# A change to a kernel

A Trainium2 kernel in Tile for eight cores. Each change is traced through the code before it is run; then its result is given, and at the end why.

## The inputs

From the reference program:

~~~python
kernel_name = 'mk_macaron_d2_jaxref_r8_523bbe'
~~~

The reference program's inputs, by name, type and shape, before any split over the cores:

~~~text
L0_attn_x: bfloat16 [2, 1024, 256]
L0_attn_w_qkv: bfloat16 [768, 256]
L0_attn_w_proj: bfloat16 [256, 256]
L0_ffn_w_fc: bfloat16 [640, 256]
L0_ffn_w_proj: bfloat16 [256, 640]
L1_attn_wq: bfloat16 [256, 256]
L1_attn_wk: bfloat16 [256, 64]
L1_attn_wv: bfloat16 [256, 64]
L1_attn_wo: bfloat16 [256, 256]
L1_ffn_w1: bfloat16 [1024, 256]
L1_ffn_b1: bfloat16 [1024]
L1_ffn_w2: bfloat16 [256, 1024]
L1_ffn_b2: bfloat16 [256]
~~~

## The kernel

This version passes the check below. Lines that stand in the diff are not repeated here, as marked.

~~~python
import concourse.bass as bass
from concourse import mybir
F32 = mybir.dt.float32
BF = mybir.dt.bfloat16
I32 = mybir.dt.int32
ALU = mybir.AluOpType
ACT = mybir.ActivationFunctionType
AX = mybir.AxisListType
def input_shard_spec():
    return {}
def kernel(tc, ins, outs):
    nc = tc.nc
    out = outs[0]
    with (
        tc.sbuf_pool(name="const", bufs=1) as cpool,
        tc.sbuf_pool(name="work", bufs=2) as wpool,
        tc.psum_pool(name="psum", bufs=1) as pp,
    ):
        Kernel(tc, nc, ins, out, cpool, wpool, pp).run()
class Kernel:
    def __init__(self, tc, nc, ins, out, cpool, wpool, pp):
        self.tc, self.nc, self.ins, self.out = tc, nc, ins, out
        self.c, self.w, self.pp = cpool, wpool, pp
    def ct(self, shape, dt, name):
        return self.c.tile(shape, dt, name=name)
    def wt(self, shape, dt, name, bufs=2):
        return self.w.tile(shape, dt, name=name, tag=name, bufs=bufs)
# ... lines 28 to 38 stand in the diff
        self.prep_ffn0()
        xa = [self.ffn0(self.x1[t], f"xa{t}") for t in range(2)]
        self.prep_l0attn()
        yT = self.ct([128, 2, 16, 2, 8], BF, "yT")
        for t in range(2):
            self.attn0(t, xa[t], yT)
        xb = [self.ffn0(self.x2[t], f"xb{t}") for t in range(2)]
        self.prep_l0proj()
        self.prep_ffn1()
        self.prep_l1attn()
        x = []
        for t in range(2):
            x2 = self.l0_proj(t, yT, xb[t])
# ... lines 52 to 62 stand in the diff
        x = ins["L0_attn_x"]
        def load(eng, name, key, shape, n=None):
            t = self.ct(shape, BF, name)
            src = ins[key] if n is None else ins[key].rearrange("(n p) d -> p n d", p=128)
            eng.dma_start(out=t[:], in_=src)
            return t
        sy, sc, g = nc.sync, nc.scalar, nc.gpsimd
        self.wfc = load(sy, "wfc", "L0_ffn_w_fc", [128, 5, 256], 5)
        self.wpr = load(sc, "wpr", "L0_ffn_w_proj", [128, 2, 640], 2)
        self.warm = self.ct([128, 1], F32, "warm")
        nc.vector.memset(self.warm[:], 0.0)
        nc.scalar.activation(out=self.warm[:], in_=self.warm[:], func=ACT.Exp)
        pid = sy.partition_id()
        b, cc = pid // 4, pid % 4
        xf = x.flatten_outer_dims()
        x1 = self.ct([128, 2, 256], BF, "x1")
        sy.dma_start(out=x1[:], in_=xf[bass.ds(pid * 256, 256), :].rearrange("(t p) d -> p t d", p=128))
        self.wqkv = load(sy, "wqkv", "L0_attn_w_qkv", [128, 6, 256], 6)
        xv = x.rearrange("b (i c t) d -> b c i t d", c=4, t=16)
        x2 = self.ct([128, 2, 256], BF, "x2")
        for t in range(2):
            src = xv[bass.ds(b, 1), bass.ds(cc, 1), t * 8 : (t + 1) * 8]
            sy.dma_start(out=x2[:, t, :], in_=src[0, 0])
        self.x1 = [x1[:, t, :] for t in range(2)]
        self.x2 = [x2[:, t, :] for t in range(2)]
        self.w1 = load(sy, "w1", "L1_ffn_w1", [128, 8, 256], 8)
        self.w2 = load(sy, "w2", "L1_ffn_w2", [128, 2, 1024], 2)
        self.wp0 = load(sy, "wp0", "L0_attn_w_proj", [128, 2, 256], 2)
        self.b1 = self.ct([128, 1024], BF, "b1")
        self.b2 = self.ct([128, 256], BF, "b2")
        nc.vector.memset(self.b1[:], 0.0)
        nc.vector.memset(self.b2[:], 0.0)
        sy.dma_start(out=self.b1[0:1, :], in_=ins["L1_ffn_b1"].unsqueeze(0))
        sy.dma_start(out=self.b2[0:1, :], in_=ins["L1_ffn_b2"].unsqueeze(0))
# ... lines 97 to 106 stand in the diff
        io = lambda name, shape, pat, base=0, cm=0, dt=F32: self._iota(name, shape, pat, base, cm, dt)
        pi = io("pi", [128, 1], [[0, 1]], 0, 1, I32)
        def icol(name, s1, op0, s2=None, op1=None):
            a = self.ct([128, 1], I32, name + "_i")
            if op1 is None:
                v.tensor_scalar(out=a[:], in0=pi[:], scalar1=s1, scalar2=None, op0=op0)
            else:
                v.tensor_scalar(out=a[:], in0=pi[:], scalar1=s1, scalar2=s2, op0=op0, op1=op1)
            f = self.ct([128, 1], F32, name)
            v.tensor_copy(out=f[:], in_=a[:])
# ... lines 117 to 122 stand in the diff
        pd16 = icol("pd16", 4, ALU.logical_shift_right)
        p16s = icol("p16s", 16, ALU.bitwise_and, 2, ALU.logical_shift_left)
        tq = self.ct([128, 1], F32, "tq")
        v.tensor_tensor(out=tq[:], in0=p15[:], in1=p16s[:], op=ALU.add)
        def eq(name, shape, pat, col, dt=BF, scale=None):
            r = io(name + "_r", shape, pat)
            o = self.ct(shape, dt, name)
            v.tensor_scalar(out=o[:], in0=r[:], scalar1=col[:, 0:1], scalar2=None, op0=ALU.is_equal)
            return o
        self.ident = eq("ident", [128, 128], [[1, 128]], pf)
        self.maskA = eq("maskA", [128, 16], [[1, 16]], p15, F32)
# ... lines 134 to 139 stand in the diff
            return o
        self.mlK, self.mlQ, self.onesK = colmask("mlK", 8), colmask("mlQ", 16), colmask("onesK", 24)
        wr = io("wr", [128, 224], [[16, 7], [64, 2], [1, 16]], -48)
        pidv = nc.vector.partition_id()
        cc = pidv % 4
        self.negm = self.ct([128, 128], BF, "negm")
        v.tensor_scalar(out=self.negm[:], in0=wr[:, bass.ds(96 - cc * 32, 128)], scalar1=tq[:, 0:1], scalar2=-1e30, op0=ALU.is_gt, op1=ALU.mult)
        self.slot = (pidv // 4) * 4
        self.onesf = self.ct([128, 128], F32, "onesf")
        g.memset(self.onesf[:], 1.0)
        self.ones1 = self.ct([128, 128], BF, "ones1")
        g.memset(self.ones1[:], 1.0)
        self.nhalf = self.ct([128, 1], F32, "nhalf")
        g.memset(self.nhalf[:], -0.5)
    def _iota(self, name, shape, pat, base, cm, dt):
        t = self.ct(shape, dt, name)
        kw = {} if dt == I32 else {"allow_small_or_imprecise_dtypes": True}
        self.nc.gpsimd.iota(t[:], pattern=pat, base=base, channel_multiplier=cm, **kw)
        return t
    def absmean(self, w, n, eps, name, on_act):
        nc = self.nc
        s = self.ct([128, 1], F32, name + "_s")
        flat = w[:].rearrange("p a b -> p (a b)")
        if on_act:
            junk = self.wt([128, 640], BF, "junk", 1)
            tot = n // 128
            nch = -(-tot // 640)
            step = tot // nch
            s = self.ct([128, nch], F32, name + "_sc")
            for i in range(nch):
                nc.scalar.activation(out=junk[:, :step], in_=flat[:, i * step : (i + 1) * step], func=ACT.Abs, accum_out=s[:, i : i + 1])
        else:
            nc.vector.tensor_reduce(out=s[:], in_=flat, axis=AX.X, op=ALU.add, apply_absolute_value=True)
        ps = self.misc([128, 1])
        nch = s.shape[1]
        for i in range(nch):
            nc.tensor.matmul(ps[:], lhsT=self.onesf[:], rhs=s[:, i : i + 1], start=i == 0, stop=i == nch - 1)
        am = self.ct([128, 1], F32, name + "_am")
        nc.vector.tensor_scalar(out=am[:], in0=ps[:], scalar1=1.0 / n, scalar2=eps, op0=ALU.mult, op1=ALU.max)
        return am
    def ternary(self, w, am, k, name, on_pool=False):
        nc = self.nc
        shape = list(w.shape)
        thr = self.ct([128, 2], F32, name + "_thr")
        nc.vector.tensor_scalar(out=thr[:, 0:1], in0=am[:], scalar1=k, scalar2=None, op0=ALU.mult)
        nc.vector.tensor_scalar(out=thr[:, 1:2], in0=am[:], scalar1=-k, scalar2=None, op0=ALU.mult)
        n = shape[1] * shape[2]
        flat = w[:].rearrange("p a b -> p (a b)")
        eng = self.nc.gpsimd if on_pool else self.nc.vector
        step = 512 if n > 1280 else n
        for i in range(0, n, step):
            a = self.wt([128, step], BF, f"tern_a{step}", 1)
            b = self.wt([128, step], BF, f"tern_b{step}", 1)
            sl = flat[:, i : i + step]
            eng.tensor_scalar(out=a[:], in0=sl, scalar1=thr[:, 0:1], scalar2=None, op0=ALU.is_gt)
            eng.tensor_scalar(out=b[:], in0=sl, scalar1=thr[:, 1:2], scalar2=None, op0=ALU.is_lt)
            eng.tensor_tensor(out=sl, in0=a[:], in1=b[:], op=ALU.subtract)
    def transposed(self, w, name, copy=None):
        nc = self.nc
        A, B = w.shape[1], w.shape[2]
        o = self.ct([128, B // 128, A * 128], BF, name)
        ncol = A * 128
        for kt in range(B // 128):
            ps = self.big([128, A * 128], BF) if ncol > 1024 else self.st([128, A * 128], BF)
            for a in range(A):
                nc.tensor.transpose(ps[:, a * 128 : (a + 1) * 128], w[:, a, kt * 128 : (kt + 1) * 128], self.ident[:])
            (copy or nc.scalar.copy)(out=o[:, kt, :], in_=ps[:])
        return o
    def prep_ffn0(self):
        nc = self.nc
        am1 = self.absmean(self.wfc, 640 * 256, 1e-5, "fc", False)
        am2 = self.absmean(self.wpr, 640 * 256, 1e-5, "pr", True)
        self.ternary(self.wfc, am1, 0.7, "fc")
        self.wfcT = self.transposed(self.wfc, "wfcT")
        self.ternary(self.wpr, am2, 0.7, "pr")
        self.wprT = self.transposed(self.wpr, "wprT")
        self.c0 = self.ct([128, 1], F32, "c0")
        nc.vector.tensor_scalar(out=self.c0[:], in0=am1[:], scalar1=am1[:, 0:1], scalar2=0.5, op0=ALU.mult, op1=ALU.mult)
        nc.vector.tensor_scalar(out=self.c0[:], in0=self.c0[:], scalar1=am2[:, 0:1], scalar2=None, op0=ALU.mult)
    def prep_l0attn(self):
        self.wqkvT = self.transposed(self.wqkv, "wqkvT")
        self.wqrep = self.ct([128, 2, 16, 8, 16], BF, "wqrep")
        for kt in range(2):
            self.nc.vector.tensor_copy(
                out=self.wqrep[:, kt],
                in_=self.wqkvT[:, kt, 0:256].rearrange("p (i d) -> p i d", d=16).unsqueeze(2).broadcast_to([128, 16, 8, 16]),
            )
    def prep_l0proj(self):
        self.wp0T = self.transposed(self.wp0, "wp0T")
    def prep_ffn1(self):
        am1 = self.absmean(self.w1, 1024 * 256, 1e-8, "w1", True)
        am2 = self.absmean(self.w2, 1024 * 256, 1e-8, "w2", True)
        self.ternary(self.w1, am1, 0.5, "w1")
        self.ternary(self.w2, am2, 0.5, "w2")
        self.w1T = self.transposed(self.w1, "w1T")
        self.w2T = self.transposed(self.w2, "w2T")
    def prep_l1attn(self):
        nc = self.nc
        g = nc.gpsimd
        self.wqA = self.ct([128, 2, 2, 4, 4, 32], BF, "wqA")
        self.wkA = self.ct([128, 2, 2, 4, 32], BF, "wkA")
        g.memset(self.wqA[:], 0.0)
        g.memset(self.wkA[:], 0.0)
        for kt in range(2):
            for grp in range(2):
                src = self.wq[:, kt, grp * 128 : (grp + 1) * 128].rearrange("p (j h d) -> p h j d", j=4, h=4)
                srk = self.wk[:, kt, grp * 32 : (grp + 1) * 32].rearrange("p (j d) -> p j d", j=4)
                for rep in range(3):
                    g.tensor_copy(out=self.wqA[:, kt, grp, :, :, rep * 8 : rep * 8 + 8], in_=src)
                    g.tensor_copy(out=self.wkA[:, kt, grp, :, rep * 8 : rep * 8 + 8], in_=srk)
# ... lines 250 to 256 stand in the diff
        self.Mst = [self.ct([128, 4, 128], BF, f"Mst{i}") for i in range(4)]
# ... lines 258 to 264 stand in the diff
        nc.vector.bn_stats(out=st[:], in_=x)
        mv = self.wt([128, 2], F32, "bnmv")
        nc.vector.bn_aggr(out=mv[:], in_=st[:])
        return mv
    def rstd(self, mv, name="rs"):
        nc = self.nc
        rs = self.wt([128, 1], F32, name)
        ve = self.wt([128, 1], F32, name + "_v")
        nc.vector.tensor_scalar(out=ve[:], in0=mv[:, 1:2], scalar1=1e-5, scalar2=None, op0=ALU.add)
        nc.gpsimd.tensor_tensor(out=rs[:], in0=ve[:], in1=self.nhalf[:], op=ALU.pow)
        return rs
    def tr2(self, xn):
        nc = self.nc
        ps = self.misc([128, 2, 128], BF)
        for kt in range(2):
            nc.tensor.transpose(ps[:, kt, :], xn[:, kt * 128 : (kt + 1) * 128], self.ident[:])
        xnT = self.wt([128, 2, 128], BF, "xnT")
        nc.vector.tensor_copy(out=xnT[:], in_=ps[:])
        return xnT
    def ln_T(self, x):
        nc = self.nc
        mv = self.stats(x)
        rs = self.rstd(mv)
        xn = self.wt([128, 256], BF, "xn")
        nc.vector.tensor_scalar(out=xn[:], in0=x, scalar1=mv[:, 0:1], scalar2=rs[:, 0:1], op0=ALU.subtract, op1=ALU.mult)
        return self.tr2(xn)
    def center_T(self, x):
        nc = self.nc
        mv = self.stats(x)
        xn = self.wt([128, 256], BF, "xn")
        nc.vector.tensor_scalar(out=xn[:], in0=x, scalar1=mv[:, 0:1], scalar2=None, op0=ALU.subtract)
        xnT = self.tr2(xn)
        r2 = self.wt([128, 1], F32, "r2")
        nc.vector.tensor_scalar(out=r2[:], in0=mv[:, 1:2], scalar1=1e-5, scalar2=None, op0=ALU.add)
        nc.vector.reciprocal(out=r2[:], in_=r2[:])
        return xnT, mv, r2
    def ffn0(self, x, name):
        nc = self.nc
        xnT, mv, r2c = self.center_T(x)
        sc = self.wt([128, 1], F32, "ffsc")
        nc.vector.tensor_scalar(out=sc[:], in0=r2c[:], scalar1=self.c0[:, 0:1], scalar2=None, op0=ALU.mult)
        h = self.big([128, 5, 128])
        for n in range(5):
            for kt in range(2):
                nc.tensor.matmul(h[:, n, :], lhsT=self.wfcT[:, kt, n * 128 : (n + 1) * 128], rhs=xnT[:, kt, :], start=kt == 0, stop=kt == 1)
        r = self.wt([128, 5, 128], BF, "ffr")
        nc.scalar.activation(out=r[:], in_=h[:], func=ACT.Relu)
        r2 = self.wt([128, 5, 128], BF, "ffr2")
        nc.vector.tensor_tensor(out=r2[:], in0=r[:], in1=r[:], op=ALU.mult)
        y = self.pv([128, 256])
        for n in range(5):
            nc.tensor.matmul(y[:], lhsT=r2[:, n, :], rhs=self.wprT[:, n, :], start=n == 0, stop=n == 4)
        xo = self.ct([128, 256], F32, name)
# ... lines 318 to 325 stand in the diff
            for i in range(4):
                n = hf * 4 + i
                nc.tensor.matmul(h[:, i, :], lhsT=self.b1[:, n * 128 : (n + 1) * 128], rhs=self.ones1[:], start=True, stop=False)
# ... lines 329 to 335 stand in the diff
        xo = self.ct([128, 256], odt, name)
        nc.vector.scalar_tensor_tensor(out=xo[:], in0=y[:], scalar=0.5, in1=x, op0=ALU.mult, op1=ALU.add)
        return xo[:]
    def attn0(self, t, xa, yT):
        nc = self.nc
        xnT, mv, r2c = self.center_T(xa)
        rs = self.rstd(mv, "rs0")
        r2q = self.wt([128, 1], F32, "r2q")
        nc.vector.tensor_scalar(out=r2q[:], in0=r2c[:], scalar1=0.25, scalar2=None, op0=ALU.mult)
        W = self.wqkvT
        kps = self.st([128, 2, 128])
        for jt in range(2):
            for kt in range(2):
                nc.tensor.matmul(kps[:, jt, :], lhsT=W[:, kt, 256 + jt * 128 : 256 + (jt + 1) * 128], rhs=xnT[:, kt, :], start=kt == 0, stop=kt == 1)
        KTt = self.wt([128, 2, 128], BF, "a0k")
        nc.scalar.copy(out=KTt[:], in_=kps[:])
        vps = self.st([128, 256])
        for kt in range(2):
            nc.tensor.matmul(vps[:], lhsT=xnT[:, kt, :], rhs=W[:, kt, 512:768], start=kt == 0, stop=kt == 1)
        Vt = self.wt([128, 16, 16], BF, "a0v")
        nc.scalar.copy(out=Vt[:].rearrange("p a b -> p (a b)"), in_=vps[:])
        Vx = self.wt([128, 16, 16, 16], BF, "a0vx")
        for a in range(16):
            if a % 4 == 1:
                nc.gpsimd.tensor_scalar(out=Vx[:, :, a, :], in0=Vt[:], scalar1=self.maskA[:, a : a + 1], scalar2=None, op0=ALU.mult)
            elif a % 4 == 3:
                nc.scalar.activation(out=Vx[:, :, a, :], in_=Vt[:], func=ACT.Copy, scale=self.maskA[:, a : a + 1])
            else:
                nc.vector.tensor_scalar(out=Vx[:, :, a, :], in0=Vt[:], scalar1=self.maskA[:, a : a + 1], scalar2=None, op0=ALU.mult)
        Q = self.wt([128, 16, 128], BF, "a0q")
        for half in range(2):
            qps = self.big([128, 8, 128])
            for i8 in range(8):
                i = half * 8 + i8
                for kt in range(2):
                    lhs = self.wqrep[:, kt, i].rearrange("p j d -> p (j d)")
                    nc.tensor.matmul(qps[:, i8, :], lhsT=lhs, rhs=xnT[:, kt, :], start=kt == 0, stop=kt == 1)
            nc.scalar.copy(out=Q[:, half * 8 : (half + 1) * 8, :], in_=qps[:])
        sps = self.st([128, 16, 16])
# ... lines 375 to 381 stand in the diff
                    in1=KTt[:, jt, :].unsqueeze(1).broadcast_to([128, 8, 128]),
                    op=ALU.mult,
                )
                for i8 in range(8):
                    nc.tensor.matmul(sps[:, half * 8 + i8, jt * 8 : (jt + 1) * 8], lhsT=pr[:, i8, :], rhs=self.onesblk[:], start=True, stop=True)
        m = self.wt([128, 16], F32, "a0m")
        nc.vector.tensor_reduce(out=m[:], in_=sps[:], axis=AX.X, op=ALU.max)
        s = self.wt([128, 16, 16], F32, "a0s")
        nc.vector.tensor_tensor(out=s[:], in0=sps[:], in1=m[:].unsqueeze(2).broadcast_to([128, 16, 16]), op=ALU.subtract)
        e = self.wt([128, 16, 16], F32, "a0e")
        nc.scalar.activation(out=e[:], in_=s[:], func=ACT.Exp, scale=r2q[:, 0:1])
        l = self.wt([128, 16], F32, "a0l")
        nc.vector.tensor_reduce(out=l[:], in_=e[:], axis=AX.X, op=ALU.add)
        nc.vector.reciprocal(out=l[:], in_=l[:])
        nc.vector.tensor_scalar(out=l[:], in0=l[:], scalar1=rs[:, 0:1], scalar2=None, op0=ALU.mult)
        P = self.wt([128, 16, 16], BF, "a0P")
        nc.vector.tensor_tensor(out=P[:].rearrange("p j i -> p i j"), in0=e[:], in1=l[:].unsqueeze(2).broadcast_to([128, 16, 16]), op=ALU.mult)
        R = self.wt([128, 16, 8, 16], BF, "a0R")
        for u in range(8):
            if u in (2, 5):
                nc.scalar.activation(out=R[:, :, u, :], in_=P[:], func=ACT.Copy, scale=self.maskU[:, u : u + 1])
            else:
                nc.vector.tensor_scalar(out=R[:, :, u, :], in0=P[:], scalar1=self.maskU[:, u : u + 1], scalar2=None, op0=ALU.mult)
        ops = self.st([128, 2, 8, 16])
        for half in range(2):
            for j in range(16):
                nc.tensor.matmul(
                    ops[:, half].rearrange("p u i -> p (u i)"),
                    lhsT=Vx[:, j, half * 8 : (half + 1) * 8, :].rearrange("p a d -> p (a d)"),
                    rhs=R[:, j].rearrange("p u i -> p (u i)"),
                    start=j == 0,
                    stop=j == 15,
                )
        for half in range(2):
            nc.vector.tensor_copy(out=yT[:, half, :, t, :], in_=ops[:, half].rearrange("p u i -> p i u"))
    def l0_proj(self, t, yT, xb):
        nc = self.nc
        z = self.st([128, 256])
        for half in range(2):
            nc.tensor.matmul(
                z[:],
                lhsT=yT[:, half, t * 8 : (t + 1) * 8].rearrange("p i a b -> p (i a b)"),
                rhs=self.wp0T[:, half, :],
                start=half == 0,
                stop=half == 1,
            )
# ... lines 428 to 434 stand in the diff
        for grp in range(2):
            for kt in range(2):
                nc.tensor.matmul(kps[:, grp, :], lhsT=self.wkA[:, kt, grp].rearrange("p j r -> p (j r)"), rhs=xnT[:, kt, :], start=kt == 0, stop=kt == 1)
        for kt in range(2):
            nc.tensor.matmul(kps[0:64, 2, :], lhsT=self.wvP[:, kt].rearrange("p d j -> p (d j)"), rhs=xnT[:, kt, :], start=kt == 0, stop=kt == 1)
        KV = self.KV[t]
        ak = self.wt([128, 2, 128], BF, "ak")
        nc.scalar.activation(out=ak[:], in_=kps[:, 0:2, :], func=ACT.Copy, scale=self.mlK[:, 0:1])
        nc.vector.scalar_tensor_tensor(out=KV[:, 0:2, :], in0=kps[:, 0:2, :], scalar=self.onesK[:, 0:1], in1=ak[:], op0=ALU.add, op1=ALU.subtract)
        nc.scalar.copy(out=KV[0:64, 2, :], in_=kps[0:64, 2, :])
        ev = self.KVall[t]
        mine = KV[:].rearrange("p a b -> p (a b)")
        with tc.collective(replica_groups=[list(range(8))], shared_outs=[ev[:]], sems=1) as cc:
            (recv,) = cc.sems
            inc = cc.remote_dma_broadcast_einops(ev[:], mine, remote_sem=recv, repeat="R p f -> S p R f")
            cc.wait_inc(recv, inc, acquire=[ev[:]])
        for grp in range(2):
            qps = self.st([128, 4, 128])
            for h in range(4):
                for kt in range(2):
                    nc.tensor.matmul(qps[:, h, :], lhsT=self.wqA[:, kt, grp, h].rearrange("p j r -> p (j r)"), rhs=xnT[:, kt, :], start=kt == 0, stop=kt == 1)
            aq = self.wt([128, 4, 128], BF, "aq")
            nc.scalar.activation(out=aq[:], in_=qps[:], func=ACT.Copy, scale=self.mlQ[:, 0:1])
            nc.vector.tensor_tensor(
                out=self.Qt[t][:, grp].rearrange("p (g h q) -> p h g q", g=4, h=4),
                in0=qps[:].rearrange("p h (g q) -> p h g q", g=4),
# ... lines 461 to 565 stand in the diff
        with tc.collective(replica_groups=[list(range(8))], shared_outs=[ev[:]], sems=1) as cc:
            (recv,) = cc.sems
            inc = cc.remote_dma_broadcast_einops(ev[:], x, remote_sem=recv, repeat="R p f -> S p R f")
            cc.wait_inc(recv, inc, acquire=[ev[:]])
        ov = self.out[:, :, :].rearrange("b (i c t) d -> b c i t d", c=4, t=16)
        engs = [nc.sync, nc.scalar]
        for r in range(8):
            dst = ov[r // 4, r % 4, t * 8 : (t + 1) * 8]
            engs[r % 2].dma_start(out=dst, in_=ev[:, r, :])
~~~

## The check

Each version is built for the chip and then run in the instruction-level simulator with its race detector on. The run must end, and the outputs must be finite and agree with the reference within bounds. A version can fail by a data race, a semaphore race, a deadlock, NaN or inf, wrong values, a read of memory that it has not written, or a refusal by the build. The simulator fills memory that was never written with NaN and refuses most reads of bytes that still belong to an earlier tile. Tile gives a tile its slot at its first write; tiles of one tag take their slots in the order in which the code first writes them, while other ready work may be reordered; a deadlock over slots is found when the kernel is built.

## Change 1, to the kernel above

~~~diff
--- before.py
+++ after.py
@@ -28,11 +28,11 @@
     def big(self, shape, dt=F32):
         return self.pp.tile(shape, dt, name="big", tag="big", bufs=2)
     def st(self, shape, dt=F32):
-        return self.pp.tile(shape, dt, name="st", tag="st", bufs=2)
+        return self.pp.tile(shape, dt, name="st", tag="st", bufs=3)
     def pv(self, shape, dt=F32):
         return self.pp.tile(shape, dt, name="pv", tag="pv", bufs=1)
     def misc(self, shape, dt=F32):
-        return self.pp.tile(shape, dt, name="misc", tag="misc", bufs=1)
+        return self.st(shape, dt)
     def run(self):
         self.loads()
         self.consts()
@@ -52,11 +52,9 @@
             x3 = self.ffn0(x2, f"x3_{t}")
             x4 = self.ffn1(x3, f"x4_{t}")
             x.append(x4)
-            self.kv_stage(t, x4)
-        for t in range(2):
-            x5 = self.attn1(t, x[t])
-            x6 = self.ffn1(x5, f"x6_{t}", BF)
-            self.emit_out(t, x6)
+            self.kv_send(t, x4)
+        with self.tc.manual_schedule(engines={mybir.EngineType.PE}):
+            self.attn1(x)
     def loads(self):
         nc = self.nc
         ins = {k: (a[:, :, :] if len(a.shape) == 3 else a[:, :] if len(a.shape) == 2 else a[:]) for k, a in self.ins.items()}
@@ -97,10 +95,12 @@
         self.wq = load(sy, "wq", "L1_attn_wq", [128, 2, 256], 2)
         self.wk = load(sy, "wk", "L1_attn_wk", [128, 2, 64], 2)
         self.wv = load(sy, "wv", "L1_attn_wv", [128, 2, 64], 2)
-        self.wo = self.ct([64, 4, 256], BF, "wo")
-        wov = ins["L1_attn_wo"].rearrange("(j h d) e -> h j d e", h=4, d=8)
-        for h in range(4):
-            sy.dma_start(out=self.wo[:, h, :], in_=wov[h])
+        self.wo = self.ct([128, 2, 4, 256], BF, "wo")
+        g.memset(self.wo[:], 0.0)
+        wov = ins["L1_attn_wo"].rearrange("(g j h d) e -> g j d h e", g=2, j=4, h=4, d=8)
+        for grp in range(2):
+            for j in range(4):
+                sy.dma_start(out=self.wo[32 * j : 32 * j + 8, grp], in_=wov[grp, j])
     def consts(self):
         nc = self.nc
         v, g = nc.vector, nc.gpsimd
@@ -117,6 +117,8 @@
             return f
         pf = self.ct([128, 1], F32, "pf")
         v.tensor_copy(out=pf[:], in_=pi[:])
+        p8m = self.ct([128, 1], F32, "p8m")
+        v.tensor_scalar(out=p8m[:], in0=pi[:], scalar1=8, scalar2=None, op0=ALU.subtract)
         p15 = icol("p15", 15, ALU.bitwise_and)
         p31 = icol("p31", 31, ALU.bitwise_and)
         p24 = icol("p24", 24, ALU.bitwise_and)
@@ -134,6 +136,7 @@
         self.maskU = eq("maskU", [128, 8], [[1, 8]], pd16, F32)
         self.onesblk = eq("onesblk", [128, 8], [[1, 8]], pd16)
         self.iq = eq("iq", [128, 128], [[0, 4], [1, 32]], p31)
+        self.sel = eq("sel", [128, 128], [[32, 4], [0, 32]], p8m)
         def colmask(name, val):
             o = self.ct([128, 1], F32, name)
             v.tensor_scalar(out=o[:], in0=p24[:], scalar1=float(val), scalar2=None, op0=ALU.is_equal)
@@ -250,7 +253,9 @@
         self.wvP = self.ct([128, 2, 8, 8], BF, "wvP")
         g.tensor_copy(out=self.wvP[:], in_=self.wv[:].rearrange("p k (j d) -> p k d j", d=8))
         self.KT = self.ct([128, 2, 8, 128], BF, "KT")
-        self.V = self.ct([128, 8, 72], BF, "V")
+        self.V = self.ct([128, 8, 8, 32], BF, "V")
+        g.memset(self.V[:], 0.0)
+        g.memset(self.V[:, :, :, 8:9], 1.0)
         self.Qt = [self.ct([128, 2, 512], BF, f"Qt{t}") for t in range(2)]
         self.KV = [self.ct([128, 3, 128], BF, f"KV{t}") for t in range(2)]
         self.KVall = [self.ct([128, 8, 384], BF, f"KVall{t}") for t in range(2)]
@@ -258,7 +263,7 @@
         for m in self.Mst:
             g.memset(m[:], 0.0)
         for t in range(2):
-            g.memset(self.KV[t][64:128, 2, :], 1.0)
+            g.memset(self.KV[t][64:128, 2, :], 0.0)
     def stats(self, x):
         nc = self.nc
         st = self.wt([128, 6], F32, "bnst")
@@ -318,8 +323,14 @@
         nc.vector.scalar_tensor_tensor(out=xo[:], in0=y[:], scalar=sc[:, 0:1], in1=x, op0=ALU.mult, op1=ALU.add)
         return xo[:]
     def ffn1(self, x, name, odt=F32):
-        nc = self.nc
-        xnT = self.ln_T(x)
+        g = self.ffn1_core(x, self.ln_T(x), name, odt, 0)
+        while True:
+            try:
+                next(g)
+            except StopIteration as e:
+                return e.value
+    def ffn1_core(self, x, xnT, name, odt, gap):
+        nc = self.nc
         r = self.wt([128, 8, 128], BF, "f1r")
         for hf in range(2):
             h = self.big([128, 4, 128])
@@ -329,7 +340,8 @@
                 for kt in range(2):
                     nc.tensor.matmul(h[:, i, :], lhsT=self.w1T[:, kt, n * 128 : (n + 1) * 128], rhs=xnT[:, kt, :], start=False, stop=kt == 1)
             nc.scalar.activation(out=r[:, hf * 4 : hf * 4 + 4, :], in_=h[:], func=ACT.Gelu)
-        y = self.pv([128, 256])
+            yield gap
+        y = self.st([128, 256])
         nc.tensor.matmul(y[:], lhsT=self.ones1[:], rhs=self.b2[:], start=True, stop=False)
         for n in range(8):
             nc.tensor.matmul(y[:], lhsT=r[:, n, :], rhs=self.w2T[:, n, :], start=False, stop=n == 7)
@@ -375,7 +387,7 @@
         prods = []
         for half in range(2):
             for jt in range(2):
-                pr = self.wt([128, 8, 128], BF, f"a0p{half}{jt}")
+                pr = self.wt([128, 8, 128], BF, "a0p", 4)
                 nc.vector.tensor_tensor(
                     out=pr[:],
                     in0=Q[:, half * 8 : (half + 1) * 8, :],
@@ -428,7 +440,7 @@
         xo = self.ct([128, 256], F32, f"xc{t}")
         nc.vector.tensor_tensor(out=xo[:], in0=z[:], in1=xb, op=ALU.add)
         return xo[:]
-    def kv_stage(self, t, x):
+    def kv_send(self, t, x):
         nc, tc = self.nc, self.tc
         xnT = self.ln_T(x)
         kps = self.st([128, 3, 128])
@@ -461,105 +473,248 @@
                 in1=aq[:].rearrange("p h (g q) -> p h g q", g=4),
                 op=ALU.subtract,
             )
+    def kv_recv(self, t):
+        nc = self.nc
+        ev = self.KVall[t]
         for s in range(2):
             nc.vector.tensor_copy(
                 out=self.KT[:, s, t * 4 : (t + 1) * 4, :].rearrange("p g (c q) -> p g c q", c=4),
                 in_=ev[:, bass.ds(self.slot, 4), s * 128 : (s + 1) * 128].rearrange("p c (g q) -> p g c q", g=4),
             )
-        VT = self.wt([72, 4, 128], BF, "VT")
+        VT = self.wt([64, 4, 128], BF, "VT")
         nc.vector.tensor_copy(
             out=VT[:].rearrange("p g (c q) -> p g c q", c=4),
-            in_=ev[0:72, bass.ds(self.slot, 4), 256:384].rearrange("p c (g q) -> p g c q", g=4),
+            in_=ev[0:64, bass.ds(self.slot, 4), 256:384].rearrange("p c (g q) -> p g c q", g=4),
         )
-        vps = self.misc([128, 4, 72], BF)
+        return VT
+    def v_tr(self, t, VT):
+        nc = self.nc
+        vps = self.st([128, 4, 64], BF)
         for g in range(4):
-            nc.tensor.transpose(vps[:, g, :], VT[:, g, :], self.ident[0:72, 0:72])
-        nc.vector.tensor_copy(out=self.V[:, t * 4 : (t + 1) * 4, :], in_=vps[:])
-    def attn1(self, t, x):
-        nc = self.nc
+            nc.tensor.transpose(vps[:, g, :], VT[:, g, :], self.ident[0:64, 0:64])
+        nc.vector.tensor_copy(
+            out=self.V[:, t * 4 : (t + 1) * 4, :, 0:8],
+            in_=vps[:].rearrange("p g (d j) -> p g j d", j=8),
+        )
+    def s_items(self, t, grp, gh):
+        nc = self.nc
+        KT, Qt, Mst = self.KT[:, grp], self.Qt[t][:, grp], self.Mst[2 * t + grp]
         g0 = 4 * t
-        Y = self.wt([128, 4, 2, 32], BF, "Y", 1)
-        for grp in range(2):
-            KT, Qt = self.KT[:, grp], self.Qt[t][:, grp]
-            Mst = self.Mst[2 * t + grp]
-            if t == 0:
-                for g in range(4):
-                    n = 128 * (g + 1)
+        items = []
+        def mm(S, g, j, lo, hi):
+            r = slice(32 * j, 32 * j + 32)
+            last = 128 * (g0 + g + 1)
+            diag = hi == last
+            nc.tensor.matmul(S[:, 0 : hi - lo], lhsT=Qt[r, g * 128 : (g + 1) * 128], rhs=KT[r].rearrange("p a b -> p (a b)")[:, lo:hi], start=True, stop=not diag)
+            return diag
+        def mm_mask(S, j, n):
+            r = slice(32 * j, 32 * j + 32)
+            nc.tensor.matmul(S[:, n - 128 : n], lhsT=self.iq[r, :], rhs=self.negm[r, :], start=False, stop=True)
+        def mcols(g):
+            return Mst[:, g, :].rearrange("p (j r) -> p j r", r=32)[:, :, 24]
+        def tile(g, js, lo, hi, dst):
+            def fn():
+                n = hi - lo
+                if len(js) == 4:
+                    S = self.big([128, 4, 256])
+                    order = [0, 2, 1, 3]
+                else:
+                    S = self.big([128, 2, 512])
+                    order = [0, 1]
+                ds = [mm(S[:, k], g, js[k], lo, hi) for k in order]
+                for k, d in zip(order, ds):
+                    if d:
+                        mm_mask(S[:, k], js[k], n)
+                nc.vector.tensor_reduce(out=dst, in_=S[:, :, 0:n], axis=AX.X, op=ALU.max, negate=True)
+            items.append((len(js) * (hi - lo) * 1.04e-3 + 0.07, fn))
+        if t == 0:
+            for g in (2 * gh, 2 * gh + 1):
+                n = 128 * (g + 1)
+                if g < 2:
+                    tile(g, [0, 1, 2, 3], 0, n, mcols(g))
+                else:
                     for jp in range(2):
-                        S = self.big([128, 2, 512])
-                        for jj in range(2):
-                            r = slice(32 * (2 * jp + jj), 32 * (2 * jp + jj) + 32)
-                            nc.tensor.matmul(S[:, jj, 0:n], lhsT=Qt[r, g * 128 : (g + 1) * 128], rhs=KT[r, 0 : g + 1, :].rearrange("p a b -> p (a b)"), start=True, stop=False)
-                            nc.tensor.matmul(S[:, jj, n - 128 : n], lhsT=self.iq[r, :], rhs=self.negm[r, :], start=False, stop=True)
-                        nc.vector.tensor_reduce(
-                            out=Mst[:, g, :].rearrange("p (j r) -> p j r", r=32)[:, 2 * jp : 2 * jp + 2, 24:25],
-                            in_=S[:, :, 0:n], axis=AX.X, op=ALU.max, negate=True,
-                        )
+                        tile(g, [2 * jp, 2 * jp + 1], 0, n, mcols(g)[:, 2 * jp : 2 * jp + 2])
+        else:
+            for g in (2 * gh, 2 * gh + 1):
+                mt = self.wt([128, 2, 4], F32, "mt", 4)
+                n = 128 * (g0 + g + 1)
+                for ch, (lo, hi) in enumerate(((0, 512), (512, n))):
+                    if hi - lo <= 256:
+                        tile(g, [0, 1, 2, 3], lo, hi, mt[:, ch, :])
+                    else:
+                        for jp in range(2):
+                            tile(g, [2 * jp, 2 * jp + 1], lo, hi, mt[:, ch, 2 * jp : 2 * jp + 2])
+                c, f = items[-1]
+                def comb(f=f, mt=mt, g=g):
+                    f()
+                    nc.vector.tensor_tensor(out=mcols(g), in0=mt[:, 0, :], in1=mt[:, 1, :], op=ALU.min)
+                items[-1] = (c + 0.07, comb)
+        return items
+    def q_item(self, t, grp, gh):
+        nc = self.nc
+        Mst, Qt = self.Mst[2 * t + grp], self.Qt[t][:, grp]
+        mps = self.st([128, 256])
+        nc.tensor.matmul(mps[:], lhsT=self.ident[:], rhs=Qt[:, gh * 256 : (gh + 1) * 256], start=True, stop=False)
+        for k in range(2):
+            nc.tensor.matmul(mps[:, k * 128 : (k + 1) * 128], lhsT=Mst[:, 2 * gh + k, :], rhs=self.ident[:], start=False, stop=k == 1)
+        Qa = self.wt([128, 256], BF, "Qa", 4)
+        nc.scalar.copy(out=Qa[:], in_=mps[:])
+        return Qa
+    def e_quads(self, t, grp, gh):
+        g0 = 4 * t
+        ga = g0 + 2 * gh
+        kbs = list(range(ga + 2))
+        return [kbs[i : i + 2] for i in range(0, len(kbs), 2)]
+    def e_item(self, t, grp, gh, pack, j, Qa):
+        nc = self.nc
+        KT = self.KT[:, grp]
+        ga = 4 * t + 2 * gh
+        r = slice(32 * j, 32 * j + 32)
+        S = self.st([128, 512])
+        off, spans = 0, []
+        for kb in pack:
+            c0 = 128 if kb == ga + 1 else 0
+            n = 256 - c0
+            diag = kb >= ga
+            nc.tensor.matmul(S[:, off : off + n], lhsT=KT[r, kb, :], rhs=Qa[r, c0:256], start=True, stop=not diag)
+            if diag:
+                nc.tensor.matmul(S[:, off : off + 128], lhsT=self.negm[r, :], rhs=self.iq[r, :], start=False, stop=True)
+            spans.append((kb, c0, off, n))
+            off += n
+        P = self.wt([128, 512], BF, "P", 10)
+        nc.scalar.activation(out=P[:, 0:off], in_=S[:, 0:off], func=ACT.Exp, scale=8.0 ** -0.5)
+        return P, spans
+    def pv_quad(self, YL, grp, gh, Ps, first, last):
+        nc = self.nc
+        nsp = len(Ps[0][1])
+        for k in range(nsp):
+            for j in range(4):
+                P, spans = Ps[j]
+                kb, c0, off, n = spans[k]
+                nc.tensor.matmul(
+                    YL[32 * j : 32 * j + 32, gh * 256 + c0 : gh * 256 + 256],
+                    lhsT=self.V[:, kb, grp * 4 + j, :], rhs=P[:, off : off + n],
+                    start=first and k == 0, stop=last and k == nsp - 1, skip_group_check=True,
+                )
+    def attn1(self, x):
+        nc = self.nc
+        phases = [(0, 0, 0), (0, 0, 1), (0, 1, 0), (0, 1, 1), (1, 0, 1), (1, 0, 0), (1, 1, 1), (1, 1, 0)]
+        S = []
+        Qas = {}
+        VTs = {}
+        def qfn(p):
+            def fn():
+                Qas[p] = self.q_item(*p)
+            return fn
+        def kvfn(t):
+            def fn():
+                VTs[t] = self.kv_recv(t)
+            return fn
+        for i, p in enumerate(phases):
+            if i in (0, 4):
+                S.append((0.0, kvfn(p[0])))
+            its = self.s_items(*p)
+            for k, (c, f) in enumerate(its):
+                S.append((c, f))
+                if k == min(1, len(its) - 1) and i in (0, 4):
+                    S.append((0.0, lambda t=p[0]: self.v_tr(t, VTs[t])))
+                if k == 0 and i > 0:
+                    S.append((0.0, qfn(phases[i - 1])))
+        S.append((0.0, qfn(phases[-1])))
+        E = []
+        for i, p in enumerate(phases):
+            packs = self.e_quads(*p)
+            for k, pk in enumerate(packs):
+                for j in range(4):
+                    E.append((p, pk, j, k == 0, k == len(packs) - 1))
+        delayed = []
+        cnt = 0
+        tS = tE = 0.0
+        si = ei = 0
+        quad = []
+        YL = {}
+        yn = {}
+        def pv(p, Ps, firstq, lastq):
+            t, grp, gh = p
+            key = (t, grp)
+            first = key not in YL
+            if first:
+                YL[key] = self.pv([128, 512])
+            self.pv_quad(YL[key], grp, gh, Ps, first, lastq)
+            if lastq and gh == (1 if t == 0 else 0):
+                ys = self.wt([128, 512], BF, "ys", 2)
+                nc.scalar.copy(out=ys[:], in_=YL[key][:])
+                delayed.append((cnt + 4, lambda: norm(key, ys)))
+        def norm(key, ys):
+            t, grp = key
+            ls = self.st([128, 512])
+            nc.tensor.matmul(ls[:], lhsT=self.sel[:], rhs=ys[:], start=True, stop=True)
+            y = self.wt([128, 4, 128], BF, "yn", 3)
+            rl = self.wt([128, 512], F32, "rl", 1)
+            nc.vector.reciprocal(out=rl[:], in_=ls[:])
+            nc.vector.tensor_tensor(
+                out=y[:].rearrange("p h (g q) -> p g h q", g=4),
+                in0=ys[:].rearrange("p (g h q) -> p g h q", g=4, h=4),
+                in1=rl[:].rearrange("p (g h q) -> p g h q", g=4, h=4), op=ALU.mult,
+            )
+            yn[key] = y
+            if grp == 1:
+                steps = self.finish_steps(t, x[t], yn[(t, 0)], y)
+                delayed.append((cnt + 4, lambda: runstep(steps)))
+        def runstep(steps):
+            n = next(steps, None)
+            if n is not None:
+                delayed.append((cnt + n, lambda: runstep(steps)))
+        def pump(force=False):
+            while True:
+                due = [d for d in delayed if force or d[0] <= cnt]
+                if not due:
+                    return
+                d = due[0]
+                delayed.remove(d)
+                d[1]()
+        while si < len(S) or ei < len(E):
+            p = E[ei][0] if ei < len(E) else None
+            ready = p is not None and p in Qas
+            if ready and (tE <= tS or si >= len(S)):
+                p, pk, j, fq, lq = E[ei]
+                ei += 1
+                P, spans = self.e_item(p[0], p[1], p[2], pk, j, Qas[p])
+                tE += sum(sp[3] for sp in spans) * 0.833e-3 + 0.06
+                quad.append((P, spans))
+                if j == 3:
+                    delayed.append((cnt + 3, lambda p=p, q=quad, fq=fq, lq=lq: pv(p, q, fq, lq)))
+                    quad = []
             else:
-                for g in range(4):
-                    n2 = 128 * (g + 1)
-                    for j in range(4):
-                        S = self.big([128, 1024])
-                        r = slice(32 * j, 32 * j + 32)
-                        q = Qt[r, g * 128 : (g + 1) * 128]
-                        nc.tensor.matmul(S[:, 0:512], lhsT=q, rhs=KT[r, 0:4, :].rearrange("p a b -> p (a b)"), start=True, stop=True)
-                        nc.tensor.matmul(S[:, 512 : 512 + n2], lhsT=q, rhs=KT[r, 4 : 5 + g, :].rearrange("p a b -> p (a b)"), start=True, stop=False)
-                        nc.tensor.matmul(S[:, 512 + n2 - 128 : 512 + n2], lhsT=self.iq[r, :], rhs=self.negm[r, :], start=False, stop=True)
-                        nc.vector.tensor_reduce(out=Mst[:, g, 32 * j + 24 : 32 * j + 25], in_=S[:, 0 : 512 + n2], axis=AX.X, op=ALU.max, negate=True)
-            mps = self.misc([128, 512])
-            nc.tensor.matmul(mps[:], lhsT=self.ident[:], rhs=Qt, start=True, stop=False)
-            for g in range(4):
-                nc.tensor.matmul(mps[:, g * 128 : (g + 1) * 128], lhsT=Mst[:, g, :], rhs=self.ident[:], start=False, stop=g == 3)
-            Qa = self.wt([128, 512], BF, "Qa")
-            nc.scalar.copy(out=Qa[:], in_=mps[:])
-            if t == 0:
-                packs = [[0], [1, 3], [2]]
-            else:
-                packs = [[0], [1], [2], [3], [4], [5, 7], [6]]
-            pv = self.pv([128, 4, 4, 9])
-            first = True
-            for pk in packs:
-                for j in range(4):
-                    r = slice(32 * j, 32 * j + 32)
-                    S = self.st([128, 512])
-                    off = 0
-                    spans = []
-                    for kb in pk:
-                        gs = max(kb - g0, 0)
-                        n = 128 * (4 - gs)
-                        diag = kb >= g0
-                        nc.tensor.matmul(S[:, off : off + n], lhsT=KT[r, kb, :], rhs=Qa[r, gs * 128 : 512], start=True, stop=not diag)
-                        if diag:
-                            nc.tensor.matmul(S[:, off : off + 128], lhsT=self.negm[r, :], rhs=self.iq[r, :], start=False, stop=True)
-                        spans.append((kb, gs, off))
-                        off += n
-                    P = self.wt([128, 512], BF, "P", 4)
-                    nc.scalar.activation(out=P[:, 0:off], in_=S[:, 0:off], func=ACT.Exp, scale=8.0 ** -0.5)
-                    for kb, gs, o in spans:
-                        for g in range(gs, 4):
-                            c = o + (g - gs) * 128
-                            nc.tensor.matmul(
-                                pv[:, g, j, :], lhsT=P[:, c : c + 128], rhs=self.V[:, kb, :].rearrange("p (d j) -> p j d", j=8)[:, grp * 4 + j, :],
-                                start=first, stop=kb == g0 + g, skip_group_check=True,
-                            )
-                            first = False
-            rl = self.wt([128, 4, 4], F32, "rl")
-            nc.vector.reciprocal(out=rl[:], in_=pv[:, :, :, 8])
-            nc.vector.tensor_tensor(
-                out=Y[:, :, grp, :].rearrange("p g (j d) -> p g j d", d=8),
-                in0=pv[:, :, :, 0:8], in1=rl[:].unsqueeze(3).broadcast_to([128, 4, 4, 8]), op=ALU.mult,
-            )
-        yps = self.misc([64, 4, 128], BF)
-        for g in range(4):
-            nc.tensor.transpose(yps[:, g, :], Y[:, g].rearrange("p a b -> p (a b)"), self.ident[:])
-        yt = self.wt([64, 4, 4, 32], BF, "yt")
-        nc.vector.tensor_copy(out=yt[:].rearrange("p h g q -> p g h q"), in_=yps[:].rearrange("p g (h q) -> p g h q", h=4))
-        z = self.misc([128, 256])
-        for h in range(4):
-            nc.tensor.matmul(z[:], lhsT=yt[:, h].rearrange("p g q -> p (g q)"), rhs=self.wo[:, h, :], start=h == 0, stop=h == 3)
+                c, f = S[si]
+                si += 1
+                f()
+                tS += c
+                if not ready:
+                    tE = max(tE, tS)
+            cnt += 1
+            pump()
+        while delayed:
+            pump(True)
+    def finish_steps(self, t, x, y0, y1):
+        nc = self.nc
+        z = self.st([128, 256])
+        for grp, y in ((0, y0), (1, y1)):
+            for h in range(4):
+                nc.tensor.matmul(z[:], lhsT=y[:, h, :], rhs=self.wo[:, grp, h, :], start=grp == 0 and h == 0, stop=grp == 1 and h == 3)
         xo = self.ct([128, 256], F32, f"x5_{t}")
         nc.vector.tensor_tensor(out=xo[:], in0=z[:], in1=x, op=ALU.add)
-        return xo[:]
+        x = xo[:]
+        mv = self.stats(x)
+        rs = self.rstd(mv)
+        xn = self.wt([128, 256], BF, "xn")
+        nc.vector.tensor_scalar(out=xn[:], in0=x, scalar1=mv[:, 0:1], scalar2=rs[:, 0:1], op0=ALU.subtract, op1=ALU.mult)
+        yield 5
+        xnT = self.tr2(xn)
+        yield 3
+        out = yield from self.ffn1_core(x, xnT, f"x6_{t}", BF, 3)
+        self.emit_out(t, out)
     def emit_out(self, t, x):
         nc, tc = self.nc, self.tc
         ev = self.ct([128, 8, 256], BF, f"fin{t}")
~~~

### Trace

1. The diff, in order.
- PSUM pools: `st` goes from 2 to 3 buffers, and `misc` becomes an alias of `st`.
- `run`: `kv_send` for both t, then `attn1(x)` once, under `manual_schedule` for PE.
- `wo`: [128,2,4,256], zeroed, filled by 8 DMAs. New `p8m` and `sel`.
- `V`: [128,8,8,32] with a ones column at 8. `KV[64:128,2]` is memset to 0.
- `ffn1`: split into a generator, with `y` moved from `pv` to `st`.
- `a0p`: one tag with 4 buffers.
- `kv_recv`/`v_tr`: split out of `kv_stage`, `VT` with 64 rows.
- Attention: `s_items`, `q_item`, `e_item`, `pv_quad`, `norm`, `finish_steps`, driven by a host-side loop.

2. PSUM space. The largest `big` is 4096 B, so 2 banks × 2 = 4. `st` holds at most 2048 B ([128,512] F32 or [128,1024] BF), so 3 banks. `pv` is 1. The total is 8 of 8.

3. `wo`. `wov[grp, j]` has order d, h, e = [8,4,256], and the target `self.wo[32 * j : 32 * j + 8, grp]` has the same shape. The memset is on `g`, bound earlier in `loads`, and Tile orders the overlapping DMAs after it. The source row (g j h d) matches the old (j h d) with j = 4g + j.

4. `sel`. The pattern [[32,4],[0,32]] gives 32·(m//32), compared with p−8. Column m therefore selects partition 32·(m//32)+8, the row that V's ones column (index 8) produces. `p8m` is written before `eq` reads it, as an fp32 scalar column. Legal and correct.

5. `V` and `VT`. Transposing VT[64,128] with the 64×64 identity gives [128,64]. The reorder "p g (d j) -> p g j d" agrees with `wvP`'s d-j order. Columns 9..31 are zero and column 8 is one, so each lhsT of 32 columns is fully written. `v_tr(0)` sits after the second S item of phase 0, and phase 0's q item comes later still, so V is written before any `pv_quad` reads it. For t=1 it follows the second item of phase 4, again before that phase's q item.

6. `pv_quad` written-bits. For key (0,0), gh=0, the pack is [0,1]. At k=0, each j starts at partitions 32j with `start=True`. The Trainium skill's PSUM page says such a start clears the bits of the whole bank in that quadrant only, so the four j do not disturb one another. kb=1 adds into columns 128:256. gh=1 has `first` False, its columns 256:512 have clear bits, and kb=0 (n=256) overwrites them all. For t=1, gh=1 comes first and gh=0 second, with the same effect. All 128 partitions × 512 columns are written before `ys` copies them. The four matmuls are different column tiles, which may share a bank.

7. `e_item`. Widths: [0,1] at t=0, gh=0 gives 256+128=384; a middle pack gives 512; the last pack of (1,1,0), [4,5], gives 384. All fit one bank. A diagonal block is closed by its mask before the second kb's `start=True`, and only one row tile j uses the tile. The exp reads exactly 0:off.

8. `P` with 10 buffers. A quad finished at count c has its pv due at c+3, so at most 2 further e items come first, and about 6 P tiles are live. With PE in program order, the pv that frees P(i−10) precedes e item i. No cycle.

9. `pv` with one buffer. Key (0,1)'s first write waits for the ACT copy of key (0,0), which needs only earlier PE work. The condition `gh == (1 if t == 0 else 0)` names the last phase of each key in the order of `phases`. `ys`, `key` and `steps` are locals of one call, so the late lambdas keep the right tiles; the loop's lambda binds `p`, `q`, `fq`, `lq`.

10. `Qa` with 4 buffers and the driver. Phase S costs are about 1.7, 4.0, 1.7, 4.0 and then 8.5, 6.4, 8.5, 6.4; E costs are about 1.5, 3.5, 1.5, 3.5, 7.4, 5.4, 7.4, 5.4. E runs whenever `tE <= tS`, so S leads by about a phase and Qa does not run out. At the end all Qas exist, so the loop terminates. `yn` (3) frees (0,0) when finish(0) starts, long before key (1,1). `mt` takes its slot at first write, so handles made early are harmless.

11. `s_items`, the wide tiles. For t=0 g=0,1 and t=1 second chunks of 128 or 256, `S = self.big([128, 4, 256])` puts k=0,1 in one bank and k=2,3 in the other. The order [0,2,1,3] issues the four starts before any mask. Does the start for k=1 hurt k=0? By step 6's rule it clears k=0's bits too, as M=128 touches all quadrants. The mask for k=0, `start=False`, then overwrites instead of adding. The diagonal block of j=0 and j=2 thus becomes 0 or −1e30, without scores.

12. Consequence of step 11. That S feeds only `tensor_reduce(... max, negate=True)`, so the row shift for j=0,2 becomes 0, or the maximum of 0 and the unmasked blocks. The own position is unmasked, giving a finite 0. The shift enters Qa row 24 and multiplies every exp of that query and the ones-column sum alike, so `norm` divides it out. The e-side scores and masks are computed afresh. If the scores are near unit size, they cannot overflow exp. Values should hold, though very large scores would not be protected.

13. Two further risks on the same tile. First, j=0 and j=1 are different row tiles writing one bank. The skill's PSUM page warns that such TensorE writes may collide, and queue order alone is not enough. The earlier layout gave each j its own bank. Whether the check's detector examines PE against PE is not settled by the printed lines. Second, these starts open a group while another in the bank is open, without `skip_group_check`; what the check tests there is not shown either.

14. `norm` and finish. `ls` is one bank, and the reciprocal reads positive sums (the diagonal is always included). Views have at most three free dims. z accumulates 8 matmuls with one start and one stop. `finish_steps` holds no PSUM tile across a yield: h is freed by Gelu before the next h needs a slot, and y is opened after the loop. The SBUF growth is small, and `a0p` gives back 8 KiB.

15. `a0p`. Four products per t, read by the `onesblk` matmuls; four buffers hold them all, and t=1 waits on t=0's reads. `KV[64:128,2]` stays written, so the broadcast reads no stale bytes.

16. Weighing. Slots, indices and written-bits close, except for the wide S tile. Its lost scores cancel in the softmax. The riskiest access is the pair of row tiles in one bank (B), then a group check (H). Neither is established by the lines, and the maximum's damage closes at the normalisation by `rl`. The forecast is a pass with moderate confidence.

Verdict before the run: it passes the check (chance of passing: 60 in 100).

### Result

The version failed with a data race.

~~~text
concourse.bass_interp.WorkerRaceCondition: Worker process crashed during simulation: 1 (exit code 1), 2 (exit code 1), 3 (exit code 1), 4 (exit code 1), 5 (exit code 1), 6 (exit code 1), 7 (exit code 1), 8 (exit code 1)
Worker 1 raised bass_rust.PsumBankConflict: PSUM bank conflict (core 0): PE WRITE(big_1341) and the earlier PE WRITE(big_1341) both use PSUM bank 3, partitions 0-31, and nothing orders them: the earlier instruction is PE instruction #957 and engine PE is only synchronized with PE instructions through #925. PSUM collision: two Tensor Engine matmuls from different row tiles (stationary operands at SBUF partitions 0 and 32, tiling mode 32x128) write the same PSUM bank quadrant (partitions 0-127 and 0-127) without ordering. The PE array runs different row tiles of one tiling mode concurrently; on  [cut]
Prior Instruction I-1342 :  PE Matmult wait:S[DVE_88]>=217 out=[dt.float32@big_1341_set:[[1024, 128], [1, 128]]] in=[dt.bfloat16@KT_998_set:[[2048, 32], [1, 128]], dt.bfloat16@Qt0_1002_set:[[1024, 32], [1, 128]]] start_tensor_calc=True stop_tensor_calc=False tile_size=(32, 128) tile_position=(0, 0) ldweights=False  layer=timed_kernel
Current Instruction I-1344 :  PE Matmult out=[dt.float32@big_1341_set+256:[[1024, 128], [1, 128]]] in=[dt.bfloat16@KT_998_set+65536:[[2048, 32], [1, 128]], dt.bfloat16@Qt0_1002_set+32768:[[1024, 32], [1, 128]]] start_tensor_calc=True stop_tensor_calc=False tile_size=(32, 128) tile_position=(32, 0) ldweights=False  layer=timed_kernel
Prior Instruction Traceback:
File "kernel.py", line 19, in kernel
Kernel(tc, nc, ins, out, cpool, wpool, pp).run()
File "kernel.py", line 57, in run
self.attn1(x)
File "kernel.py", line 692, in attn1
f()
File "kernel.py", line 524
~~~

## Trying a fix

Step 13 found this fault. The tile is big_1341, written by I-1342 (row tile 0) and I-1344 (row tile 32, +256) in PSUM bank 3. The repair gives each j its own bank: two js per `[128, 2, 512]` tile, which also cures step 11's lost scores.

~~~diff
--- before.py
+++ after.py
@@ -516,10 +516,6 @@
             def fn():
                 n = hi - lo
-                if len(js) == 4:
-                    S = self.big([128, 4, 256])
-                    order = [0, 2, 1, 3]
-                else:
-                    S = self.big([128, 2, 512])
-                    order = [0, 1]
+                S = self.big([128, 2, 512])
+                order = [0, 1]
                 ds = [mm(S[:, k], g, js[k], lo, hi) for k in order]
                 for k, d in zip(order, ds):
@@ -531,9 +527,6 @@
             for g in (2 * gh, 2 * gh + 1):
                 n = 128 * (g + 1)
-                if g < 2:
-                    tile(g, [0, 1, 2, 3], 0, n, mcols(g))
-                else:
-                    for jp in range(2):
-                        tile(g, [2 * jp, 2 * jp + 1], 0, n, mcols(g)[:, 2 * jp : 2 * jp + 2])
+                for jp in range(2):
+                    tile(g, [2 * jp, 2 * jp + 1], 0, n, mcols(g)[:, 2 * jp : 2 * jp + 2])
         else:
             for g in (2 * gh, 2 * gh + 1):
@@ -541,9 +534,6 @@
                 n = 128 * (g0 + g + 1)
                 for ch, (lo, hi) in enumerate(((0, 512), (512, n))):
-                    if hi - lo <= 256:
-                        tile(g, [0, 1, 2, 3], lo, hi, mt[:, ch, :])
-                    else:
-                        for jp in range(2):
-                            tile(g, [2 * jp, 2 * jp + 1], lo, hi, mt[:, ch, 2 * jp : 2 * jp + 2])
+                    for jp in range(2):
+                        tile(g, [2 * jp, 2 * jp + 1], lo, hi, mt[:, ch, 2 * jp : 2 * jp + 2])
                 c, f = items[-1]
                 def comb(f=f, mt=mt, g=g):
~~~

Each S tile now has one row tile per bank, and a reused slot waits for `tensor_reduce`. `big` stays at 4 banks, so PSUM stays at 8. Every narrow item becomes two; `comb` still wraps the last of them, and `v_tr` still precedes the first `pv_quad`. The modelled costs grow by 0.07 per split, too little to exhaust the four `Qa` buffers. A later fault hidden by the first is the remaining risk; a pass is likely. Chance of passing: 85 in 100.

The patched version passed the check.

The run confirms that giving each head its own bank clears the reported conflict; no second fault showed. The patched version was not run on a chip. The patch cures the fault. Its three hunks make one repair, tested together. It gives up the four-head tile of the narrow chunks, which now take two tiles and two `tensor_reduce` calls. The printed code shows no other place to mend.

## Why change 1 failed

The deciding rule is in the message and in the PSUM page of the Trainium skill: different row tiles may not write one bank quadrant at the same time, and software must order them. Queue order is all that Tile gives two TensorE writes into one tile with no other engine's access between them. Before the change each head wrote a bank of its own, in `self.big([128, 2, 512])` or in its own `self.big([128, 1024])`. A chip would be harmed: the page measured error 1004 at four or more fp32 columns per matmul, and these write at least 128.

The trace in hindsight. Step 13 found the exact pair, "j=0 and j=1 are different row tiles writing one bank", and then left it open because the detector's treatment of PE against PE was "not settled by the printed lines". Step 16 turned that into a pass. The rule alone was enough to forecast a failure, with the `[128, 4, 256]` shape and the slice on 32·j.

Step 11's second fault, a `start=True` clearing the neighbour's bits so that the mask overwrites, follows from the same page. No run shows its effect; the patched version lacks it, since each head has its own bank.

Step 12 cancels the wrong shift algebraically but bounds neither overflow nor underflow by a computed score; its "cannot overflow" was not shown. Step 10's 8.5 for the phases with t=1 and gh=1 comes to about 8.7 by the cost formula; the slip does not touch the cause.

To carry over. When a repacking puts outputs of matmuls from different row tiles of one tiling mode (here the 32-row slices) into one PSUM tile, compute each output's bank and quadrants; if two row tiles share them without ordering, queue order on TensorE does not make it safe.
